# A change to a kernel

A Trainium2 kernel in raw Bass. Each change is traced through the code before it is run; then its result is given, and at the end why.

## The inputs

The reference program's inputs, by name, type and shape:

~~~text
x: float32 [1250, 512]
src: int32 [40000]
dst: int32 [40000]
edge_attr_128: float32 [40000, 128]
edge_weight: float32 [40000]
L0_gnn_wc: float32 [512, 512]
L0_gnn_wn: float32 [512, 512]
L0_gnn_bias: float32 [512]
L1_gnn_Wq: float32 [2, 512, 512]
L1_gnn_bq: float32 [2, 512]
L1_gnn_Wk: float32 [2, 512, 512]
L1_gnn_Wv: float32 [2, 512, 512]
L1_gnn_Wo: float32 [2, 512, 512]
L1_gnn_bo: float32 [2, 512]
L1_gnn_W1: float32 [2, 256, 512]
L1_gnn_b1: float32 [2, 256]
L1_gnn_W2: float32 [2, 512, 256]
L1_gnn_b2: float32 [2, 512]
L1_gnn_g1: float32 [2, 512]
L1_gnn_beta1: float32 [2, 512]
L1_gnn_g2: float32 [2, 512]
L1_gnn_beta2: float32 [2, 512]
L1_gnn_ln_g: float32 [512]
L1_gnn_ln_b: float32 [512]
L2_gnn_W: float32 [512, 512]
L2_gnn_b: float32 [512]
L3_gnn_W_edge: float32 [128, 512]
L3_gnn_b_edge: float32 [512]
L3_gnn_eps: float32 []
L3_gnn_W1: float32 [512, 1024]
L3_gnn_b1: float32 [1024]
L3_gnn_g1: float32 [1024]
L3_gnn_be1: float32 [1024]
L3_gnn_W2: float32 [1024, 512]
L3_gnn_b2: float32 [512]
L3_gnn_g2: float32 [512]
L3_gnn_be2: float32 [512]
L3_gnn_gA: float32 [512]
L3_gnn_bA: float32 [512]
L3_gnn_M1: float32 [512, 1024]
L3_gnn_M2: float32 [1024, 512]
L3_gnn_gB: float32 [512]
L3_gnn_bB: float32 [512]
~~~

## The kernel

This version passes the check below. Parts that the changes do not touch are left out, as marked.

~~~python
import collections
import concourse.bass as bass
from concourse import mybir
F32 = mybir.dt.float32
F32R = mybir.dt.float32r
F16 = mybir.dt.float16
BF16 = mybir.dt.bfloat16
I32 = mybir.dt.int32
U32 = mybir.dt.uint32
U16 = mybir.dt.uint16
ALU = mybir.AluOpType
ACT = mybir.ActivationFunctionType
# ... lines 13 to 15 left out
D = 512
# ... lines 17 to 45 left out
NEVER = -2.0 ** 100
# ... lines 47 to 70 left out
class Norm:
    def __init__(self, nc, r, name, n, pieces=3):
        self.n = n
        self.pieces = r.take(name + "_pieces", [P, n, pieces, 6], F32)
        self.mean_var = r.take(name + "_mean_var", [P, n, 2], F32)
        self.var, self.dev = r.take(name + "_var", [P, n], F32), r.take(name + "_dev", [P, n], F32)
    def stats(self, dve, me, b, *rows):
# ... lines 78 to 80 left out
        me.mark(dve.bn_aggr(self.mean_var[:, b, :], self.pieces[:, b, 0:len(rows), :]))
    def variance(self, dve, me, ready, first=0, end=None):
        dve.wait_ge(me.sem, me.n)
        dve.tensor_scalar(self.var[:, first:end], self.mean_var[:, first:end, 1], EPS, None, ALU.add).then_inc(ready, 1)
    def invert(self, dve, me, first=0, end=None):
        me.then(dve.reciprocal(self.dev[:, first:end], self.dev[:, first:end]))
    def affine(self, dve, me, b, rows, gain, shift):
        me.then(dve.scalar_tensor_tensor(rows, rows, self.mean_var[:, b, 0:1], gain, ALU.subtract, ALU.mult))
        return dve.scalar_tensor_tensor(rows, rows, self.dev[:, b:b + 1], shift, ALU.mult, ALU.add)
    def apply(self, dve, b, rows):
        return dve.tensor_scalar(rows, rows, self.mean_var[:, b, 0:1], self.dev[:, b:b + 1], ALU.subtract, ALU.mult)
# ... lines 92 to 155 left out
def sort_edges(nc, k, a):
    S = nc.alloc_semaphore
# ... lines 158 to 213 left out
    with nc.Block() as block:
# ... lines 215 to 487 left out
        def _(act):
# ... lines 489 to 504 left out
            for c in range(PE_COLS):
# ... lines 506 to 509 left out
                for q, part in BY_ACT[c % 2]:
                    last = act.activation(col_part[0:EP, u, q, :], col_hot[0:EP, u, :], ACT.Copy, scale=part(k, ew_high, ew_low, c))
# ... lines 512 to 518 left out
            for i in range(CLEARED - BY_DVE_LAST - BY_POOL):
                act.activation(acc_c[:, i, :], k.node_row[:, 0:512], ACT.Copy, scale=0.0)
# ... lines 521 to 542 left out
def edge_matrices(nc, k, features):
    S = nc.alloc_semaphore
# ... lines 545 to 555 left out
    with nc.Block() as block:
# ... lines 557 to 608 left out
        def _(act):
            with act.Fori(0, NPAIR // 2) as i:
                for u in range(2):
# ... lines 612 to 615 left out
                    for j in range(GT):
                        for q in range(2):
                            last = act.activation(hot_rest[:, u, j, q, :], hot_dst[:, u, :, j], ACT.Copy, scale=k.slot_w[:, 1 + q, bass.ds(tile0 + j, 1)])
# ... lines 619 to 640 left out
        S = nc.alloc_semaphore
# ... lines 642 to 666 left out
def layer0(nc, k, a, following):
    S = nc.alloc_semaphore
# ... lines 669 to 692 left out
    norm = Norm(nc, after_weights, "norm0", NB)
# ... lines 694 to 699 left out
    with nc.Block() as block:
# ... lines 701 to 762 left out
        def _(act):
# ... lines 764 to 776 left out
            for s in range(NB):
# ... lines 778 to 783 left out
                act.activation(k.log_counts[:, s, :], k.acc_c[:, s, :], ACT.Relu, bias=never[:], scale=NEVER).then_inc(absent, 1)
# ... lines 785 to 791 left out
            act.sqrt(norm.dev[:], norm.var[:]).then_inc(dev_ready, 1)
# ... lines 793 to 804 left out
        def _(dve):
# ... lines 806 to 825 left out
            for s in range(NB):
# ... lines 827 to 830 left out
                norm.stats(dve, me, s, y[:, s, :])
            norm.variance(dve, me, var_ready)
            dve.wait_ge(dev_ready, 1)
            norm.invert(dve, me)
            for b in range(NB):
                norm.apply(dve, b, y[:, b, :]).then_inc(x1_ready, 1)
# ... lines 837 to 883 left out
    S = at.sem
# ... lines 885 to 934 left out
        o, (first, wide) = n % 12 // 3, EVEN[n % 3]
# ... lines 936 to 965 left out
        before = n - AHEAD_Q
# ... lines 967 to 982 left out
def project_scalar(act, k, at):
    act.wait_ge(at.bq_scaled, 1)
    for n in range(12):
# ... lines 986 to 988 left out
        first, wide = EVEN[n % 3]
        act.activation(at.whole[:, n // 3 % 2, first:first + wide], k.bank[:, Q_RING[n % AHEAD_Q], 0:wide], ACT.Identity,
                       bias=at.bq[:, n // 3:n // 3 + 1], scale=DH ** -0.5).then_inc(at.q_copied, 1)
# ... lines 992 to 997 left out
        first, wide = EVEN[n % 3]
# ... lines 999 to 1044 left out
def attend(nc, k, a, l, at, features):
    S = at.sem
# ... lines 1047 to 1071 left out
    UNITS = 2
# ... lines 1073 to 1083 left out
    with nc.Block() as block:
# ... lines 1085 to 1106 left out
        def _(pe):
# ... lines 1108 to 1128 left out
            def unit_free(item):
                i = turn_of[item]
                if i >= UNITS:
                    kind, n, u = turns[i - UNITS]
                    pe.wait_ge(low_made if kind == "p" else inv_copied, 2 * n + u + 1)
# ... lines 1134 to 1172 left out
        def _(act):
            def exp(n):
# ... lines 1175 to 1178 left out
                act.activation(rows, rows, ACT.Exp, bias=bound[:, n % 4:n % 4 + 1], scale=-1.0,
# ... lines 1180 to 1211 left out
        def _(dve):
            me = Steps(nc, dve, at.sem("attend_dve"))
            def take(n):
# ... lines 1215 to 1218 left out
                dve.tensor_tensor_reduce(out=thirds(p[:, n % AHEAD, :]), in0=k.bank[:, 0:3, 0:THIRD], in1=thirds(k.log_counts[:, n % NB, :]),
                                         scale=-1.0, scalar=-NEVER / 2, op0=ALU.add, op1=ALU.min, accum_out=bound[:, n % 4:n % 4 + 1]).then_inc(taken, 1)
# ... lines 1221 to 1255 left out
def finish_layer(nc, k, a, l, at, following, entry):
    S = at.sem
# ... lines 1258 to 1270 left out
    norm = Norm(nc, r, "bn", KC)
    scale, shift = r.take("bn_scale", [P, KC], F32), r.take("bn_shift", [P, KC], F32)
# ... lines 1273 to 1283 left out
    with nc.Block() as block:
# ... lines 1285 to 1388 left out
        def _(act):
# ... lines 1390 to 1395 left out
            def root(turn, o):
                act.wait_ge(var_ready, turn * KC + o + 1)
                act.sqrt(norm.dev[:, o:o + 1], norm.var[:, o:o + 1]).then_inc(dev_ready, 1)
            def apply(turn, o):
                act.wait_ge(affine_ready, turn * KC + o + 1)
                x = k.x1t[:, o, 0:W3E]
                if not turn:
                    act.activation(x_parts[0][:, o, 0:W3E], x, ACT.Identity, bias=shift[:, o:o + 1], scale=scale[:, o:o + 1]).then_inc(x_part_made, 1)
                    act.wait_ge(x_part_made, o + 1)
                act.activation(x, x, ACT.Identity, bias=shift[:, o:o + 1], scale=scale[:, o:o + 1]).then_inc(x_ready if turn else x_full_made, 1)
# ... lines 1406 to 1425 left out
            for o in range(KC):
# ... lines 1427 to 1429 left out
                if following:
                    act.wait_ge(affine_ready, o + 1)
                    for first, wide in PIECES if o == KC - 1 else ((0, NP),):
                        x = k.x1t[:, o, first:min(first + wide, W3)]
                        act.activation(following.x_high[:, o, first:min(first + wide, W3)], x, ACT.Identity,
                                       bias=shift[:, o:o + 1], scale=scale[:, o:o + 1]).then_inc(following.x_high_made, 1)
                        act.wait_ge(following.x_high_made, o + 1 if first == 0 else o + (2 if first == PIECES[1][0] else 3))
                        act.activation(x, x, ACT.Identity, bias=shift[:, o:o + 1], scale=scale[:, o:o + 1]).then_inc(following.x_full_made, 1)
# ... lines 1438 to 1440 left out
        def _(dve):
# ... lines 1442 to 1446 left out
            def add_and_norm(done, added, bias, gain, beta, turn, ring):
                def normalise(o):
                    dve.wait_ge(dev_ready, turn * KC + o + 1)
                    norm.invert(dve, me, o, o + 1)
                    me.then(dve.tensor_tensor(scale[:, o:o + 1], norm.dev[:, o:o + 1], at.vec[:, gain + o:gain + o + 1], ALU.mult))
                    me.then(dve.tensor_tensor(shift[:, o:o + 1], norm.mean_var[:, o, 0:1], scale[:, o:o + 1], ALU.mult))
# ... lines 1453 to 1457 left out
                    dve.tensor_scalar(k.x1t[:, o, 0:W3], k.x1t[:, o, 0:W3], scale[:, o:o + 1], shift[:, o:o + 1], ALU.mult, ALU.add).then_inc(x_ready, 1)
# ... lines 1459 to 1466 left out
                for n in range(3 * KC):
# ... lines 1468 to 1474 left out
                    if n % 3 == 2:
                        dve.wait_ge(added, n + 1)
                        norm.stats(dve, me, o, *(k.x1t[:, o, c:min(c + wide, N)] for c, wide in EVEN))
                        norm.variance(dve, me, var_ready, o, o + 1)
# ... lines 1479 to 1507 left out
def layer_state(nc, k, a, l):
# ... lines 1509 to 1534 left out
    def load_tiles(sp, h):
        u, pair = h % 2, h // 2
        rows = slice(DH * u, DH * (u + 1))
        for j, (to, kind) in enumerate(((at.keys[0:DH, u, :], 2), (at.keys[DH:P, u, :], 3),
                                        (at.queries[0:DH, u, :], 0), (at.queries[DH:P, u, :], 0),
                                        (at.queries_low[0:DH, u, :], 1), (at.queries_low[DH:P, u, :], 1))):
            sp.dma_start(to.bitcast(F32), k.qk_dram[kind, pair, rows, :]).then_inc(at.loaded[u][j], 16)
# ... lines 1542 to 1569 left out
    S = nc.alloc_semaphore
# ... lines 1571 to 1586 left out
    S = nc.alloc_semaphore
# ... lines 1588 to 1596 left out
    for n, (first, end) in enumerate(BATCHES):
# ... lines 1598 to 1600 left out
def layer2(nc, k, a, messages, entry):
    S = nc.alloc_semaphore
# ... lines 1603 to 1620 left out
    norms = [Norm(nc, r, f"norm2{j}", NB) for j in range(3)]
    offset = r.take("l2_offset", [P, NB], F32)
    last_batches = ((0, 4), (4, 6), (6, 8), (8, 9), (9, NB))
    x = k.x3
# ... lines 1625 to 1628 left out
    with nc.Block() as block:
# ... lines 1630 to 1693 left out
        def _(act):
# ... lines 1695 to 1698 left out
            def root(j, n):
                first, end = (NORM_BATCHES, NORM_BATCHES, last_batches)[j][n]
                act.wait_ge(var_ready, 2 * n + j + 1 if j < 2 else 2 * len(NORM_BATCHES) + n + 1)
                act.sqrt(norms[j].dev[:, first:end], norms[j].var[:, first:end]).then_inc(dev_ready, 1)
            def apply(n):
                act.wait_ge(offset_ready, n + 1)
                for b in range(*NORM_BATCHES[n]):
                    act.activation(z[:, b, :], z[:, b, :], ACT.Identity, bias=offset[:, b:b + 1], scale=norms[1].dev[:, b:b + 1]).then_inc(x2_ready, 1)
# ... lines 1707 to 1709 left out
            def scale_rows(b):
                act.wait_ge(h_done, b + 1)
                act.activation(h[:, b, :], k.bank[:, 4 + b % 2, :], ACT.Copy, scale=dinv[:, b:b + 1]).then_inc(h_scaled, 1)
                act.activation(h_high[:, b, :], k.bank[:, 4 + b % 2, :], ACT.Copy, scale=dinv[:, b:b + 1]).then_inc(h_high_made, 1)
# ... lines 1714 to 1746 left out
        def _(dve):
# ... lines 1748 to 1751 left out
            for n, (first, end) in enumerate(NORM_BATCHES):
                for b in range(first, end):
                    dve.wait_ge(z_copied, b + 1)
                    norms[0].stats(dve, me, b, z[:, b, :])
                norms[0].variance(dve, me, var_ready, first, end)
# ... lines 1757 to 1762 left out
                norms[0].invert(dve, me, first, end)
                for b in range(first, end):
                    dve.wait_ge(x1b_ready, b + 1)
                    me.then(norms[0].affine(dve, me, b, z[:, b, :], gain[:], entry.x1[:, b, :]))
                    norms[1].stats(dve, me, b, z[:, b, :])
                norms[1].variance(dve, me, var_ready, first, end)
                dve.wait_ge(dev_ready, 2 * n + 2)
                norms[1].invert(dve, me, first, end)
                dve.scalar_tensor_tensor(offset[:, first:end], norms[1].mean_var[:, first:end, 0], -1.0, norms[1].dev[:, first:end],
# ... lines 1772 to 1789 left out
            for n, (first, end) in enumerate(last_batches):
                for b in range(first, end):
# ... lines 1792 to 1799 left out
                    norms[2].stats(dve, me, b, x[:, b, :])
                norms[2].variance(dve, me, var_ready, first, end)
                dve.wait_ge(dev_ready, 2 * len(NORM_BATCHES) + n + 1)
                norms[2].invert(dve, me, first, end)
                for b in range(first, end):
                    norms[2].apply(dve, b, x[:, b, :]).then_inc(x3_ready, 1)
# ... lines 1806 to 1812 left out
def edge_messages(nc, k, a, messages):
    S = nc.alloc_semaphore
# ... lines 1815 to 1828 left out
    with nc.Block() as block:
# ... lines 1830 to 1901 left out
        def _(act):
# ... lines 1903 to 1912 left out
            def apart_from(g, u, j):
                act.activation(distance[:, u, j, :], k.row128f[:], ACT.Abs, bias=k.slot_dst[:, bass.ds(g * GT + j, 1)], scale=-1.0).then_inc(apart, 1)
            def relu(i, u, first=False, last=False, rest=None):
# ... lines 1916 to 1918 left out
                for j in range(GT):
                    act.wait_ge(added_x, g * GT + 2 * GT + j + 1)
                    act.activation(whole[:] if is_whole(u, j) else high[:, u, j, :], msg[:, j, :], ACT.Relu).then_inc(relu_done, 1)
                    if j == 0:
                        act.wait_ge(apart, g * GT + GT)
                        act.activation(hot[:, u], distance[:, u], ACT.Relu, bias=one[:], scale=-1.0).then_inc(hot_ready, 1)
# ... lines 1925 to 1948 left out
        def _(dve):
# ... lines 1950 to 1977 left out
            dve.tensor_scalar(agg, k.x3[:].rearrange("p b f -> p (b f)"), messages.one_eps[:], None, ALU.mult).then_inc(agg_added, 2)
# ... lines 1979 to 1992 left out
    S = nc.alloc_semaphore
# ... lines 1994 to 2004 left out
def widen(nc, k, a, narrow):
    S = nc.alloc_semaphore
# ... lines 2007 to 2010 left out
    var_ready, dev_ready, scaled, turned_z, gelu_high, gelu_low = (
# ... lines 2012 to 2017 left out
    norm = Norm(nc, r, "norm31", NB)
# ... lines 2019 to 2027 left out
    with nc.Block() as block:
# ... lines 2029 to 2054 left out
        def _(pe):
# ... lines 2056 to 2076 left out
            for item in plan:
# ... lines 2078 to 2085 left out
                else:
# ... lines 2087 to 2089 left out
                    pe.wait_ge(scaled, end)
# ... lines 2091 to 2097 left out
        def _(act):
# ... lines 2099 to 2105 left out
            for n, (batch, c) in enumerate(turns):
                first, end = BATCHES[batch]
                if c == 0:
                    act.wait_ge(var_ready, batch + 1)
                    act.sqrt(norm.dev[:, first:end], norm.var[:, first:end]).then_inc(dev_ready, 1)
                act.wait_ge(turned_z, n + 1)
                if n >= 2:
                    act.wait_ge(gelu_low, n - 1)
                wide_of = (end - first) * P
                act.activation(gelu[:, n % 2, 0:wide_of], k.bank[:, n % 4, 0:wide_of], ACT.Gelu, bias=vec[:, 2 * KC + c:2 * KC + c + 1], scale=vec[:, c:c + 1])
                act.activation(k.wide_t[:, first:end, 0, c, :], k.bank[:, n % 4, 0:wide_of].rearrange("p (b n) -> p b n", n=P), ACT.Gelu,
                               bias=vec[:, 2 * KC + c:2 * KC + c + 1], scale=vec[:, c:c + 1]).then_inc(gelu_high, 1)
        @block.vector
        def _(dve):
            me = Steps(nc, dve, "widen_dve")
            for b in range(NB):
                dve.wait_ge(h_high, b + 1)
                dve.tensor_tensor(k.wide_t[:, b, 1, 0:KC, :], k.bank[:, b % 4, :].rearrange("p (c n) -> p c n", c=KC),
                                  k.wide_t[:, b, 0, 0:KC, :].bitcast(F32), ALU.subtract).then_inc(h_low, 1)
                if b in (5, 9):
                    c = b // 4 * 2 - 1
                    dve.wait_ge(w_high, c + 1)
                    dve.tensor_tensor(w[:, 1, c, :], raw[:, c, :], w[:, 0, c, :].bitcast(F32), ALU.subtract).then_inc(w_low[1], 1)
            dve.wait_ge(vec_turned, 1)
            dve.tensor_copy(vec[:], k.bank[:, 7, 0:4 * KC]).then_inc(vec_copied, 1)
            dve.wait_ge(bias_loaded, 16)
            def lower(n):
                batch, c = turns[n]
                first, end = BATCHES[batch]
                dve.wait_ge(gelu_high, n + 1)
                dve.tensor_tensor(k.wide_t[:, first:end, 1, c, :], gelu[:, n % 2, 0:(end - first) * P].rearrange("p (b n) -> p b n", n=P),
                                  k.wide_t[:, first:end, 0, c, :].bitcast(F32), ALU.subtract).then_inc(gelu_low, 1)
            def normalise(batch):
                first, end = BATCHES[batch]
                dve.wait_ge(dev_ready, batch + 1)
                norm.invert(dve, me, first, end)
                for j in range(first, end):
                    norm.apply(dve, j, wide[:, j, :]).then_inc(scaled, 1)
            n, batch = 0, 0
            for item in plan:
                if item[0] == "turn":
                    lower(n)
                    n += 1
                    if n == 2 * KC * batch and batch == len(BATCHES) - 1:
                        normalise(batch)
                    continue
                b = item[1]
                dve.wait_ge(wide_done, b + 1)
                dve.tensor_tensor(wide[:, b, :].rearrange("p (o n) -> p o n", o=2), k.bank[:, 4 + 2 * (b % 2):6 + 2 * (b % 2), :],
                                  bias[:].rearrange("p (o n) -> p o n", o=2), ALU.add).then_inc(wide_added, 1)
                dve.wait_ge(wide_added, b + 1)
                norm.stats(dve, me, b, wide[:, b, 0:D], wide[:, b, D:D2])
                first, end = BATCHES[batch]
                if b == end - 1:
                    norm.variance(dve, me, var_ready, first, end)
                    if batch < len(BATCHES) - 1:
                        normalise(batch)
                        batch += 1
            dve.wait_ge(narrow.bias_summed, 1)
            dve.tensor_copy(narrow.m1_bias[:], k.bank[:, 4, 0:2 * KC]).then_inc(narrow.bias_copied, 1)
            dve.wait_ge(narrow.bias_copied, 1)
def finish_model(nc, k, a, out, narrow):
    S = nc.alloc_semaphore
    w, w_high, w_low = narrow.w, narrow.w_high, narrow.w_low
    m1_raw, m1_high, m1_low = narrow.m1_raw, S("m1_high"), S("m1_low")
    m2_loaded, m2_high, m2_low = [S(f"m2_loaded{j}") for j in range(KC)], S("m2_high"), S("m2_low")
    rows_loaded, last_rows_loaded = S("rows32_loaded"), S("last_rows_loaded")
    done, added, scaled, gelu_done, x3_added, result = [[S(f"{name}{w}") for w in "ab"] for name in
                                                        ("narrow_done_", "narrow_added_", "n_scaled_", "n_gelu_", "n_x3_added_", "n_result_")]
    var_ready, dev_ready = [[S(f"{name}{w}") for w in "ab"] for name in ("n_var_ready_", "n_dev_ready_")]
    affine_rows_loaded, offset_ready = S("affine_rows_loaded"), S("n_offset_ready")
    h_turned, h_high, h_low, m_done, gelu_high, gelu_low = S("ha_turned"), S("ha_high"), S("ha_low"), S("m_done"), S("m_gelu_high"), S("m_gelu_low")
    stored = S("out_stored")
    NPIECES = 2 * KC
    FIRST, SECOND = ((0, 2), (2, 4), (4, 6), (6, 8), (8, NB)), ((0, 2), (2, 4), (4, 6), (6, 8), (8, 9), (9, NB))
    r = Region(nc, k.wide_end + 4 * 2 * 2 * KC * D, narrow.end)
    m1_at = r.at
    m1 = r.take("m1_w", [P, 2, KC, D2], F32R)
    gelu = r.take("m_gelu", [P, 2, 512], F32)
    rows_at = r.at
    rows = [r.take(f"row32_{j}", [P, D], F32) for j in range(3)]
    r.at = rows_at + 4 * (NB - 8) * 2 * KC * P
    rows_end = r.at
# ... lines 2189 to 2196 stand in the diff
    gain_b, shift_b = (Region(nc, m1_at + 4 * D * j, m1_at + 4 * D * (j + 1)).take(f"row32_{n}_b", [P, D], F32) for j, n in enumerate(("gain", "beta")))
    WB = 4 * 2 * 2 * KC * P
    m2_raw = narrow.raw
    ht = [Region(nc, k.agg_end + 4 * WB, k.agg_end + 6 * WB).take("ha_t0", [P, 4, 2, KC, P], F32R),
          Region(nc, k.agg_end + 8 * WB, k.agg_end + 10 * WB).take("ha_t1", [P, 4, 2, KC, P], F32R),
          Region(nc, rows_at, rows_end).take("ha_t2", [P, NB - 8, 2, KC, P], F32R)]
    y = k.agg
    def turned_rows(b):
        return ht[b // 4][:, b % 4]
    pieces = [(batch, o) for batch in range(len(BATCHES)) for o in range(NPIECES)]
    TURNS, RING = (2, 3), (4, 5, 6, 7, 0, 1)
    last_banks = TURNS + RING
    FIRST_TURNS = TURNS + RING[4:6]
    LATE = 8
    assert len(pieces) % len(RING) == 0
    def turn_bank(b):
        return FIRST_TURNS[b] if b < len(FIRST_TURNS) else TURNS[b % 2]
    order = [("first", 0), ("first", 1), ("second", 0), ("second", 1)]
    order += [("turn", b) for b in range(4)]
    order += [("first", 2), ("first", 3), ("second", 2), ("second", 3)]
    order += [("turn", b) for b in range(4, 8)]
    order += [("first", 4)] + [("piece", n) for n in range(4)] + [("second", 4)] + [("piece", n) for n in range(4, 7)]
    order += [("turn", 8), ("piece", 7), ("turn", 9)]
    tensor_order = [("piece", 0), ("turn", 4), ("turn", 5), ("piece", 1), ("turn", 6), ("turn", 7)] + [("piece", n) for n in range(2, 10)]
    tensor_order += [("turn", 8), ("piece", 10), ("turn", 9)] + [("piece", n) for n in range(11, len(pieces))]
    for n in range(8, len(pieces)):
        order.append(("piece", n))
        if n - 8 < NB:
            order.append(("gain", n - 8))
    step_of = {item: n for n, item in enumerate([item for item in order if item[0] in ("first", "second")])}
    last_steps = [("first", 0)]
    for n in range(1, len(SECOND)):
        last_steps += [("first", n), ("second", n - 1)]
    last_steps.append(("second", len(SECOND) - 1))
    with nc.Block() as block:
        @block.sync
        def _(sp):
            def load(to, matrix, j, sem):
                sp.dma_start(to[:, 2 * j:2 * j + 2, :], matrix[2 * j * P:2 * (j + 1) * P, :].rearrange("(c p) n -> p c n", p=P)).then_inc(sem, 16)
            for row, v in zip(rows, (a.L3_gnn_b2, a.L3_gnn_g2, a.L3_gnn_be2)):
                sp.dma_start(row[:], row_of(v)).then_inc(rows_loaded, 16)
            for row, v in ((gain_a, a.L3_gnn_gA), (shift_a, a.L3_gnn_bA)):
                sp.dma_start(row[:], row_of(v)).then_inc(affine_rows_loaded, 16)
            sp.wait_ge(done[0], NB)
            for j in range(KC):
                load(m2_raw, a.L3_gnn_M2, j, m2_loaded[j])
            sp.wait_ge(m_done, len(pieces))
            for row, v in ((gain_b, a.L3_gnn_gB), (shift_b, a.L3_gnn_bB)):
                sp.dma_start(row[:], row_of(v)).then_inc(last_rows_loaded, 16)
            for b in range(NB):
                sp.wait_ge(result[1], b + 1)
                n = last_rows(b)
                sp.dma_start(out[b * P:b * P + n, :], y[0:n, b, :]).then_inc(stored, 16)
            sp.wait_ge(stored, 16 * NB)
        @block.gpsimd
        def _(pool):
            for b in range(NB):
                pool.wait_ge(gelu_done[0], b + 1)
                pool.tensor_tensor(y[:, b, :], y[:, b, :], k.x3[:, b, :], ALU.add).then_inc(x3_added[0], 1)
            for j in range(KC):
                pool.wait_ge(m2_high, j + 1)
                pool.tensor_tensor(w[:, 1, 2 * j:2 * j + 2, :], m2_raw[:, 2 * j:2 * j + 2, :], w[:, 0, 2 * j:2 * j + 2, :].bitcast(F32), ALU.subtract).then_inc(m2_low, 1)
            pool.wait_ge(last_rows_loaded, 32)
# ... lines 2260 to 2265 stand in the diff
                exact(pe, k.bank[:, bank, :], lambda q, c: k.wide_t[:, b, q, c, :], lambda q, c: w[:, q, c, :], range(2 * KC),
                      arrive).then_inc(done[which], 1)
            def turn(b):
                pe.wait_ge(result[0], b + 1)
                if b < len(FIRST_TURNS):
                    pe.wait_ge(added[0], len(FIRST_TURNS))
                else:
                    pe.wait_ge(h_low, b - 1 if b >= 6 else b - 3)
                for c in range(KC):
                    t = pe.transpose(k.bank[:, turn_bank(b), c * P:(c + 1) * P], y[:, b, c * P:(c + 1) * P], k.ident[:])
                t.then_inc(h_turned, 1)
            def piece(n):
                batch, o = pieces[n]
                first, end = BATCHES[batch]
                if n == 0:
                    pe.wait_ge(added[0], 8)
                if n == 4:
                    pe.wait_ge(added[0], NB)
                if n >= len(RING):
                    pe.wait_ge(gelu_high, n - len(RING) + 1)
                if o == 0:
                    pe.wait_ge(h_low, end)
                exact(pe, k.bank[:, RING[n % len(RING)], 0:(end - first) * P], lambda q, c: m1[:, q, c, o * P:(o + 1) * P],
                      lambda q, c: ht[batch][:, 0:end - first, q, c, :], range(KC),
                      (lambda c: pe.wait_ge(m1_low, c + 1)) if n == 0 else None).then_inc(m_done, 1)
            for b in range(NB):
                if b >= 8:
                    pe.wait_ge(added[0], b - 7)
                    pe.wait_ge(h_low, FIRST_TURNS.index(b % 8) + 1)
                product(0, b, b % 8, (lambda c: pe.wait_ge(w_low, c // 2 + 1)) if b == 0 else None)
                if b == 6:
                    for n in range(len(FIRST_TURNS)):
                        turn(n)
            for kind, n in tensor_order:
                (turn if kind == "turn" else piece)(n)
            for b in range(NB):
                if b == 0:
                    pe.wait_ge(h_low, NB)
                if len(TURNS) <= b < len(last_banks):
                    pe.wait_ge(gelu_high, len(pieces) - len(RING) + b - len(TURNS) + 1)
                if b >= len(last_banks):
                    pe.wait_ge(added[1], b - len(last_banks) + 1)
                batch = [n for n, (first, end) in enumerate(BATCHES) if first <= b < end][0]
                pe.wait_ge(gelu_low, NPIECES * (batch + 1))
                product(1, b, last_banks[b % len(last_banks)], (lambda c: pe.wait_ge(m2_low, c // 2 + 1)) if b == 0 else None)
        @block.scalar
        def _(act):
            def root(which, j, span, step):
                first, end = span
                act.wait_ge(var_ready[which], step + 1)
                act.sqrt(norms[which][j].dev[:, first:end], norms[which][j].var[:, first:end]).then_inc(dev_ready[which], 1)
            for j in range(1, KC):
                act.wait_ge(narrow.w_loaded[j], 16)
                act.copy(w[:, 0, 2 * j:2 * j + 2, :], narrow.raw[:, 2 * j:2 * j + 2, :]).then_inc(w_high, 1)
            for c in range(KC):
                act.activation(m1[:, 0, c, :], m1_raw[:, c, :], ACT.Copy, scale=narrow.gain_col[:, c:c + 1]).then_inc(m1_high, 1)
            for kind, n in order:
                if kind == "first":
                    root(0, 0, FIRST[n], step_of[kind, n])
                    for b in range(*FIRST[n]):
                        act.wait_ge(scaled[0], b + 1)
                        act.activation(y[:, b, :], y[:, b, :], ACT.Gelu).then_inc(gelu_done[0], 1)
                elif kind == "second":
                    root(0, 1, FIRST[n], step_of[kind, n])
                    act.wait_ge(offset_ready, n + 1)
                    for b in range(*FIRST[n]):
                        act.activation(y[:, b, :], y[:, b, :], ACT.Identity, bias=offset[:, b:b + 1],
                                       scale=norms[0][1].dev[:, b:b + 1]).then_inc(result[0], 1)
                elif kind == "turn":
                    act.wait_ge(h_turned, n + 1)
                    act.copy(turned_rows(n)[:, 0], k.bank[:, turn_bank(n), :].rearrange("p (c n) -> p c n", c=KC)).then_inc(h_high, 1)
                elif kind == "piece":
                    batch, o = pieces[n]
                    first, end = BATCHES[batch]
                    act.wait_ge(m_done, n + 1)
                    if n >= 2:
                        act.wait_ge(gelu_low, n - 1)
                    from_bank = k.bank[:, RING[n % len(RING)], 0:(end - first) * P]
                    bias = narrow.m1_bias[:, o:o + 1]
                    act.activation(gelu[:, n % 2, 0:(end - first) * P], from_bank, ACT.Gelu, bias=bias)
                    act.activation(k.wide_t[:, first:end, 0, o, :], from_bank.rearrange("p (b n) -> p b n", n=P), ACT.Gelu, bias=bias).then_inc(gelu_high, 1)
                    if LATE <= n < LATE + KC:
                        j = n - LATE
                        act.wait_ge(m2_loaded[j], 16)
# ... lines 2350 to 2355 stand in the diff
                        act.activation(y[:, b, :], y[:, b, :], ACT.Identity, bias=last_offset[:, b:b + 1], scale=norms[1][1].dev[:, b:b + 1]).then_inc(result[1], 1)
        @block.vector
        def _(dve):
            me = Steps(nc, dve, "finish_model_dve")
            def first_norm(which, span, step):
                first, end = span
                norm, banks = norms[which][0], (tuple(range(8)), last_banks)[which]
                for b in range(first, end):
                    dve.wait_ge(done[which], b + 1)
                    dve.tensor_tensor(y[:, b, :], k.bank[:, banks[b % 8], :], y[:, b, :] if which else rows[0][:], ALU.add).then_inc(added[which], 1)
                    dve.wait_ge(added[which], b + 1)
                    norm.stats(dve, me, b, y[:, b, :])
                norm.variance(dve, me, var_ready[which], first, end)
# ... lines 2369 to 2374 stand in the diff
                    norm.affine(dve, me, b, y[:, b, :], gain, shift).then_inc(scaled[which], 1)
            def second_norm(which, span, step):
# ... lines 2377 to 2383 stand in the diff
                norm.invert(dve, me, first, end)
                if not which or span in SECOND[:APPLIED]:
                    shift, ready = ((offset, offset_ready), (last_offset, last_offset_ready))[which]
                    dve.scalar_tensor_tensor(shift[:, first:end], norm.mean_var[:, first:end, 0], -1.0, norm.dev[:, first:end],
                                             ALU.mult, ALU.mult).then_inc(ready, 1)
                    return
                for b in range(first, end):
                    norm.apply(dve, b, y[:, b, :]).then_inc(result[1], 1)
            for j in range(1, KC):
                dve.wait_ge(w_high, j + 1)
                dve.tensor_tensor(w[:, 1, 2 * j:2 * j + 2, :], narrow.raw[:, 2 * j:2 * j + 2, :], w[:, 0, 2 * j:2 * j + 2, :].bitcast(F32), ALU.subtract).then_inc(w_low, 1)
            for c in range(KC):
                dve.wait_ge(m1_high, c + 1)
                dve.scalar_tensor_tensor(m1[:, 1, c, :], m1_raw[:, c, :], narrow.gain_col[:, c:c + 1], m1[:, 0, c, :].bitcast(F32), ALU.mult, ALU.subtract).then_inc(m1_low, 1)
            dve.wait_ge(rows_loaded, 16 * len(rows))
            for kind, n in order:
                if kind == "first":
                    first_norm(0, FIRST[n], step_of[kind, n])
                elif kind == "second":
                    second_norm(0, FIRST[n], step_of[kind, n])
                elif kind == "turn":
                    dve.wait_ge(h_high, n + 1)
                    dve.tensor_tensor(turned_rows(n)[:, 1], k.bank[:, turn_bank(n), :].rearrange("p (c n) -> p c n", c=KC), turned_rows(n)[:, 0].bitcast(F32),
                                      ALU.subtract).then_inc(h_low, 1)
                elif kind == "gain":
                    dve.wait_ge(affine_rows_loaded, 32)
                    me.then(dve.tensor_tensor(y[:, n, :], y[:, n, :], gain_a[:], ALU.mult))
                    me.then(dve.tensor_tensor(y[:, n, :], y[:, n, :], shift_a[:], ALU.add))
                else:
                    batch, o = pieces[n]
                    first, end = BATCHES[batch]
                    dve.wait_ge(gelu_high, n + 1)
                    dve.tensor_tensor(k.wide_t[:, first:end, 1, o, :], gelu[:, n % 2, 0:(end - first) * P].rearrange("p (b n) -> p b n", n=P),
                                      k.wide_t[:, first:end, 0, o, :].bitcast(F32), ALU.subtract).then_inc(gelu_low, 1)
            dve.wait_ge(last_rows_loaded, 32)
            for step, (kind, n) in enumerate(last_steps):
                (first_norm if kind == "first" else second_norm)(1, SECOND[n], step)
            dve.wait_ge(result[1], NB)
class Names:
    pass
def program(nc, a, out):
    Region.times.clear()
    k = Names()
    k.slots3_dram = nc.dram_tensor("slots3_dram", (P * NT, REC), F32).ap()
    k.at_dram = nc.dram_tensor("at_dram", (NB, P, NB, P), F32).ap()
    k.table_dram = nc.dram_tensor("table_dram", (NP, D), F32).ap()
    k.qk_dram = nc.dram_tensor("qk_dram", (4, HP, P, NP), F32).ap()
    k.features_dram = nc.dram_tensor("features_dram", (NG, P, GT * ED), F32).ap()
    k.x1_dram = nc.dram_tensor("x1_dram", (NP, D), F32).ap()
    k.bank = nc.alloc_psum_tensor("bank", [P, 8, 512], F32)
    r = Region(nc, ARENA, ARENA_END)
    k.ident = r.take("ident", [P, P], F32)
    k.row128f_at = r.at
    k.row128f = r.take("row128f", [P, P], F32)
    k.blk = r.take("blk", [1, NG], I32)
    k.slot_dst = r.take("slot_dst", [P, NT], F32)
    k.src_idx = r.take("src_idx", [P, NT], U32)
    k.deg = r.take("deg", [P, NB], F32)
    k.deg_end = k.late_start = r.at
    k.id_idx = r.take("id_idx", [P, NT], U32)
    k.layers_start = r.at
    k.before = r.take("before", [P, P], F32)
    k.ones = r.take("ones", [P, P], F32)
    k.node_row_at = r.at
    k.node_row = r.take("node_row", [P, NP], F16)
    k.row128 = r.take("row128", [P, P], F16)
    k.row_of_each = r.take("row_of_each", [P, P, GT], F16)
    k.row_of_each_end = r.at
    k.groups_row = r.take("groups_row", [P, NPAIR + 2], F32)
    k.pad_rows = r.take("pad_rows", [P, 1], F32)
    k.part_of = r.take("part_of", [P, 1], F32)
    k.shared_end = r.at
    k.alpha = r.take("alpha", [P, NB, D], F32)
    k.beta = r.take("beta_high", [P, NB, D], F32R)
    k.rec_at = r.at
    k.rec = r.take("rec", [P, EC, REC], F32)
    k.slot3_src, k.slot3_dst, k.slot_w0 = r.take("slot3_src", [P, NTX], F32), r.take("slot3_dst", [P, NTX], F16), r.take("slot_w0", [P, NTX], BF16)
    k.slot_w_at = r.at
    k.slot_w = Region(nc, r.at, k.slot_w_at + 5 * 4 * EC).take("slot_w", [P, 4, NTX], F32)
    k.slot_w_end = r.at = k.slot_w_at + 5 * 4 * EC
# ... lines 2464 to 2487 left out
    k.x3 = r.take("x3", [P, NB, D], F32)
# ... lines 2489 to 2506 left out
def kernel(**inputs):
# ... lines 2508 to 2512 left out
    for name in _INS:
# ... lines 2514 to 2516 left out
        a.__dict__[name] = nc.dram_tensor(f"in_{name}", array.shape, mybir.dt.from_np(array.dtype), kind="ExternalInput").ap()
    out = nc.dram_tensor("out_0", (N, D), F32, kind="ExternalOutput").ap()
    program(nc, a, out)
    return run_bass_kernel_spmd(nc, [arrays], core_ids=[0]).results[0]["out_0"]
~~~

## The check

Each version is built for the chip and then run in the instruction-level simulator with its race detector on. The run must end, and the outputs must be finite and agree with the reference within bounds. A version can fail by a data race, a semaphore race, a deadlock, NaN or inf, wrong values, a read of memory that it has not written, or a refusal by the build. The simulator fills memory that was never written with NaN and refuses most reads of bytes that still belong to an earlier tile.

## Change 1, to the kernel above

~~~diff
--- before.py
+++ after.py
@@ -2189,8 +2189,9 @@
     norms = [[None, None], [Norm(nc, r, f"norm32b{j}", NB, 1) for j in range(2)]]
     shift_a = r.take("row32_beta_a", [P, D], F32)
     offset, last_offset = r.take("norm32a_offset", [P, NB], F32), r.take("norm32b_offset", [P, NB], F32)
-    last_offset_ready = S("n_last_offset_ready")
+    last_offset_ready, centred, unshifted, shifted = S("n_last_offset_ready"), S("n_last_centred"), S("n_last_unshifted"), S("n_last_shifted")
     APPLIED = 4
+    SHIFTED = 6
     r = Region(nc, k.row128f_at, k.deg_end)
     gain_a = r.take("row32_gain_a", [P, D], F32)
     norms[0] = [Norm(nc, r, f"norm32a{j}", NB, 1) for j in range(2)]
@@ -2260,6 +2261,10 @@
             for b in range(NB):
                 pool.wait_ge(x3_added[0], b + 1)
                 pool.tensor_tensor(k.x3[:, b, :], k.x3[:, b, :], shift_b[:], ALU.add).then_inc(x3_added[1], 1)
+            for b in range(SHIFTED):
+                pool.wait_ge(x3_added[1], b + 1)
+                pool.wait_ge(unshifted, b + 1)
+                pool.tensor_tensor(y[:, b, :], y[:, b, :], k.x3[:, b, :], ALU.add).then_inc(shifted, 1)
         @block.tensor
         def _(pe):
             def product(which, b, bank, arrive=None):
@@ -2350,6 +2355,10 @@
                         act.copy(w[:, 0, 2 * j:2 * j + 2, :], m2_raw[:, 2 * j:2 * j + 2, :]).then_inc(m2_high, 1)
             for step, (kind, n) in enumerate(last_steps):
                 root(1, kind == "second", SECOND[n], step)
+                if kind == "first":
+                    for b in range(SECOND[n][0], min(SECOND[n][1], SHIFTED)):
+                        act.wait_ge(centred, b + 1)
+                        act.activation(y[:, b, :], y[:, b, :], ACT.Copy, scale=norms[1][0].dev[:, b:b + 1]).then_inc(unshifted, 1)
                 if kind == "second" and n < APPLIED:
                     act.wait_ge(last_offset_ready, n + 1)
                     for b in range(*SECOND[n]):
@@ -2369,6 +2378,9 @@
                 dve.wait_ge(dev_ready[which], step + 1)
                 norm.invert(dve, me, first, end)
                 for b in range(first, end):
+                    if which and b < SHIFTED:
+                        dve.scalar_tensor_tensor(y[:, b, :], y[:, b, :], norm.mean_var[:, b, 0:1], gain_b[:], ALU.subtract, ALU.mult).then_inc(centred, 1)
+                        continue
                     if which:
                         dve.wait_ge(x3_added[1], b + 1)
                     gain, shift = (gain_b[:], k.x3[:, b, :]) if which else (rows[1][:], rows[2][:])
@@ -2377,7 +2389,10 @@
                 first, end = span
                 norm = norms[which][1]
                 for b in range(first, end):
-                    dve.wait_ge(scaled[1] if which else x3_added[0], b + 1)
+                    if which and b < SHIFTED:
+                        dve.wait_ge(shifted, b + 1)
+                    else:
+                        dve.wait_ge(scaled[1] if which else x3_added[0], b + 1 - SHIFTED * which)
                     norm.stats(dve, me, b, y[:, b, :])
                 norm.variance(dve, me, var_ready[which], first, end)
                 dve.wait_ge(dev_ready[which], step + 1)
~~~

### Trace

1. Hunks in order.
- Setup: allocates semaphores `centred`, `unshifted`, `shifted` beside `last_offset_ready`, and sets `SHIFTED = 6`. No buffer is added.
- Pool: after the `shift_b` loop, six adds `y[:, b, :] += k.x3[:, b, :]`. It waits on `x3_added[1]` and `unshifted` and increments `shifted`.
- Scalar: after each "first" root, in-place scaling of `y` rows below 6 by `norms[1][0].dev`. It waits on `centred` and increments `unshifted`.
- Vector, `first_norm`: rows below 6 of the last pass get only subtract and multiply by `gain_b`, and increment `centred`. `affine`, with its `scaled[1]`, is left for rows 6 and up.
- Vector, `second_norm`: rows below 6 wait on `shifted`; rows 6 and up wait `scaled[1]` at `b + 1 - SHIFTED * which`.

2. Arithmetic. The old `affine` computed `(rows - mean) * gain`, then `rows * dev + shift`, with `gain_b[:]` and `k.x3[:, b, :]` as gain and shift. The new chain does `ALU.subtract, ALU.mult` with the same mean and `gain_b[:]`, then ACT `Copy` with `scale=norms[1][0].dev[:, b:b + 1]`, then the Pool add of `k.x3`. Does the x3 operand hold x3 plus `shift_b`? The Pool waits `x3_added[1], b + 1`, which the `shift_b` add increments. The same expression results, in fp32, so only rounding could differ.

3. Vector, first step: `first_norm(1, (0, 2), 0)`. Rows 0 and 1 are added, `added[1]` is waited, and stats are taken. `norm.variance` waits `me.sem, me.n`, so `bn_aggr` and the pieces it read are complete and the mean is safe. Then `dev_ready[1] >= 1` and `norm.invert`, which goes through `me.then`. The body of `Steps` is left out, but `widen` calls `norm.invert` and then `norm.apply`, which reads `dev` with no other wait. On the printed usage, `then` therefore includes the wait. The centring instruction reads and writes `y` in place, after `dve.wait_ge(added[which], b + 1)` covered the preceding write.

4. Does ACT read `dev` before the reciprocal has landed? ACT writes sqrt into `dev[:, 0:2]` and DVE inverts in place. Only after the invert's wait is the instruction carrying `centred` issued. ACT waits `centred, b + 1`: values 1 and 2 for rows 0 and 1. So both the `y` row and the `dev` column are ordered by that wait. Later sqrt calls write other columns: 2:4, 4:6, 6:8, 8:9 and 9:NB.

5. The write of `y` by ACT against earlier DVE reads: `bn_stats` on row b was covered by `variance`'s wait, and the centring instruction by its own increment. The Pool's write comes after `pool.wait_ge(unshifted, b + 1)`, attached to the ACT instruction itself. The stats read comes after `dve.wait_ge(shifted, b + 1)`. Each hand of the row from engine to engine has its own completion wait.

6. Pool beside Pool. The Trainium skill's GPSIMD page warns that consecutive Pool instructions do not synchronise the eight cores. Here `k.x3` written by the `shift_b` add is read by a later Pool add, and the wait on `x3_added[1]` stands between. For rows 0 to 5 the value needed is 1 to 6, met only by that loop's own increments in order.

7. `scaled[1]` counting. Its only printed increment is now for rows 6 to NB-1, and its only printed wait is in `second_norm`. Row 6 waits 6+1-6 = 1, row 7 waits 2, row 8 waits 3, and the last row waits NB-6, which equals the number of increments. For `which` 0, `SHIFTED * which` is 0 and the wait stays on `x3_added[0]`. `act.wait_ge(scaled[0], b + 1)` belongs to the first pass and is untouched.

8. Could the engines wait on each other for ever? `last_steps` is first 0, first 1, second 0, first 2, second 1, first 3, second 2, first 4, second 3, first 5, second 4, second 5.
- Step 0: DVE raises `var_ready[1]` to 1, ACT gives `dev_ready` 1, DVE gives `centred` 2, ACT gives `unshifted` 2.
- Step 1: DVE raises `var_ready` to 2 without needing `shifted`; ACT reaches this root after rows 0 and 1. `centred` 4, then `unshifted` 4.
- Step 2: DVE waits `shifted` 1 and 2, which the Pool gives from `unshifted` 2. Then `var_ready` 3, ACT root, `last_offset_ready` 1, ACT applies rows 0 and 1.
- Step 3 (first 2): rows 4 and 5 bring `centred` to 6. ACT arrives after step 2's apply, whose offset DVE already gave.
- Step 5 (first 3): `range(6, min(8, 6))` is empty. First 4 gives `range(8, 6)` and first 5 `range(9, 6)`, both empty as well. DVE's branch `b < SHIFTED` agrees with this.

No cycle appears.

9. Can the Pool reach its new loop in time? It first needs `last_rows_loaded` 32, sent by SP after `m_done`, and `x3_added[0]` for every row, from its own first loop, fed by `gelu_done[0]`. None of these depends on the last pass. DVE also waits `last_rows_loaded, 32` before `last_steps`, so `gain_b` is loaded before centring.

10. The final apply on rows 0 to 5: ACT overwrites `y` after `last_offset_ready`, which DVE gives after stats, themselves after `shifted`. So the Pool's write precedes ACT's, transitively. `result[1]` is incremented by ACT for rows 0 to 7 and by DVE from row 8. DVE's second 4 waits for a `dev_ready` whose sqrt sits behind ACT's apply of second 3, and the Trainium skill calls the ScalarE queue strict FIFO. The stores' row order is thus kept.

11. Operand legality. The Pool add has SBUF operands only, `y` and `k.x3`. ACT `Copy` with a `[P, 1]` scale operand is the form ScalarE takes. The centring instruction has the shape of `affine`'s first one. It neither marks `me` nor needs to, since `centred` orders its consumer.

12. PSUM: which engine touches banks is unchanged. PE still waits on `added[1]` for reuse, given before centring.

13. Semaphores: three more are allocated. The Trainium skill gives 256 per core. The total over the program lies in left-out lines, so no refusal is shown here; it remains a residual doubt.

14. Weighing. No fault was found on the printed lines. The riskiest new access is ACT's read of `norms[1][0].dev`, inverted in place by DVE; it is closed by `act.wait_ge(centred, b + 1)` following the invert's own wait. Next is the stats read of the Pool's row, closed by `dve.wait_ge(shifted, b + 1)`. The forecast is that the version passes, with small doubt over the unseen semaphore total and the body of `Steps`.

Verdict before the run: it passes the check (chance of passing: 90 in 100).

### Result

The version passed the check. It also gave the right result on a Trainium2 chip.

## Why change 1 passed

A near version failed with a data race:

~~~text
RaceCondition: Single-core race (core 0)
READ(agg_19824) without proper synchronization with prior op WRITE(agg_19824) which is Pool instruction #1074, but this READ is only synchronized with Pool instructions through #1073.
Prior Instruction I-23338 :  PL TensorTensor wait:S[n_last_unshifted]>=5 out=[dt.float32@agg_19824_set+2048:[[5120, 128], [1, 512]]] in=[dt.float32@agg_19824_set+2048:[[5120, 128], [1, 512]], dt.float32@x3_18709_set+2048:[[5120, 128], [1, 512]]] op=AluOpType.add  update:S[n_scaled_b]++1
[cut]
~~~

From that version to this one:

~~~diff
--- before.py
+++ after.py
@@ -2190,5 +2190,5 @@
     shift_a = r.take("row32_beta_a", [P, D], F32)
     offset, last_offset = r.take("norm32a_offset", [P, NB], F32), r.take("norm32b_offset", [P, NB], F32)
-    last_offset_ready, centred, unshifted = S("n_last_offset_ready"), S("n_last_centred"), S("n_last_unshifted")
+    last_offset_ready, centred, unshifted, shifted = S("n_last_offset_ready"), S("n_last_centred"), S("n_last_unshifted"), S("n_last_shifted")
     APPLIED = 4
     SHIFTED = 6
@@ -2265,5 +2265,5 @@
                 pool.wait_ge(x3_added[1], b + 1)
                 pool.wait_ge(unshifted, b + 1)
-                pool.tensor_tensor(y[:, b, :], y[:, b, :], k.x3[:, b, :], ALU.add).then_inc(scaled[1], 1)
+                pool.tensor_tensor(y[:, b, :], y[:, b, :], k.x3[:, b, :], ALU.add).then_inc(shifted, 1)
         @block.tensor
         def _(pe):
@@ -2390,5 +2390,8 @@
                 norm = norms[which][1]
                 for b in range(first, end):
-                    dve.wait_ge(scaled[1] if which else x3_added[0], b + 1)
+                    if which and b < SHIFTED:
+                        dve.wait_ge(shifted, b + 1)
+                    else:
+                        dve.wait_ge(scaled[1] if which else x3_added[0], b + 1 - SHIFTED * which)
                     norm.stats(dve, me, b, y[:, b, :])
                 norm.variance(dve, me, var_ready[which], first, end)
~~~

The place where it could most easily have broken is DVE's read of a row that the Pool finishes, because DVE runs ahead: in `last_steps`, ("first", 3) comes before ("second", 2). Rows 6 and 7 therefore pass through `norm.affine(...).then_inc(scaled[which], 1)` before DVE takes the statistics of rows 4 and 5.

In the near version the Pool's rows 0 to 5 also incremented `scaled[1]`. When DVE waited for 5 on row 4, four Pool increments (rows 0 to 3) and DVE's own two already made 6. The wait could pass with the Pool's row 4 unfinished. The message fits: Pool #1074 waits `S[n_last_unshifted]>=5`, updates `n_scaled_b` and writes `agg_19824_set+2048`, which is row 4; the READ is synchronised only through #1073. The reader is cut from the message; it is likely the `norm.stats` read of row 4. Rows 0 to 3 were safe there because their second steps precede ("first", 3).

Here the Pool increments `shifted`, and `dve.wait_ge(shifted, b + 1)` counts Pool rows alone, so 5 means that row 4 has landed. `scaled[1]` keeps DVE's rows 6 and up, waited from 1 by `b + 1 - SHIFTED * which`. The rule, from code and message: a count shows a row done only if other rows' increments cannot bring the semaphore to it before that row is done.

The trace in hindsight. The forecast was right. Step 7 decided it, with step 5: it recounted `scaled[1]` as rows 6 and up only, with row 6 waiting for 1 and the last row for NB-6, while step 5 put `shifted` between the Pool's write and the stats read. The trace did not say why one shared semaphore would fail, namely that rows 6 and 7 are scaled before second 2. Steps 3 and 13 rested on left-out lines, the body of `Steps` and the semaphore total; the pass shows that the build found room and that the checker accepted the ordering in step 3. The separate chip run gave the right result.

To carry over. When part of a row loop moves to another engine, check whether both engines increment one semaphore while the consumer counts rows in order. If one engine can run ahead to later rows, its increments can meet a wait meant for the other's row.
